# A change to a kernel

A Trainium2 kernel in raw Bass. Each change is traced through the code before it is run; then its result is given, and at the end why.

## The inputs

The reference program's inputs, by name, type and shape:

~~~text
L0_attn_x: float32 [16, 512, 128]
L0_attn_context: float32 [2, 256, 128]
L0_attn_Wqkvu: float32 [512, 128]
L0_attn_bqkvu: float32 [512]
L0_attn_Wout: float32 [128, 128]
L0_attn_bout: float32 [128]
L0_attn_theta: float32 [16, 1, 8]
L0_attn_ln_w: float32 [128]
L0_attn_ln_b: float32 [128]
L0_ffn_gate_weight: float32 [16, 128]
L0_ffn_We_gate: float32 [16, 128, 64]
L0_ffn_We_up: float32 [16, 128, 64]
L0_ffn_We_down: float32 [16, 64, 128]
L0_ffn_Ws_gate: float32 [128, 128]
L0_ffn_Ws_up: float32 [128, 128]
L0_ffn_Ws_down: float32 [128, 128]
L1_attn_ln_scale: float32 [128]
L1_attn_ln_bias: float32 [128]
L1_attn_wq: float32 [128, 128]
L1_attn_wk: float32 [128, 128]
L1_attn_wv: float32 [128, 128]
L1_ffn_w1: float32 [128, 512]
L1_ffn_b1: float32 [512]
L1_ffn_w2: float32 [512, 128]
L1_ffn_b2: float32 [128]
~~~

## The kernel

This version passes the check below. Parts that the changes do not touch are left out, as marked.

~~~python
from contextlib import ExitStack
import numpy as np
import concourse.bass as bass
from concourse import mybir
F32 = mybir.dt.float32
F32R = mybir.dt.float32r
ALU = mybir.AluOpType
ACT = mybir.ActivationFunctionType
AX = mybir.AxisListType
P = 128
NB = 16
N = 512
T = N // P
D = 128
H, DH = 16, 8
E = 16
I_E = 64
TE = E * I_E // P
NT = TE + 1
FT = 4
GRP = 4
HG = H // GRP
# ... lines 23 to 29 left out
    def __init__(self, sem, per, pre=0):
        self.sem, self.per, self.pre = sem, per, pre
    def at(self, i, n):
        return i * self.per + (self.pre + n)
class Chain:
    def __init__(self, eng, sem):
        self.eng, self.sem, self.n = eng, sem, 0
    def step(self, ins):
        ins.then_inc(self.sem, 1)
        self.n += 1
    def settle(self, but=0):
        self.eng.wait_ge(self.sem, self.n - but)
MAX_ROW = 3 * DH
ATT, MLP = "att", "mlp"
SIDE = [ATT, MLP, ATT, MLP]
SIDE_BATCH = [0, 1, 1, 0]
MAIN_BATCH = [1, 1, 0, 0]
NM = len(SIDE)
# ... lines 48 to 59 stand in the diff
            return ctx.enter_context(nc.sbuf_tensor(name, shape, dt))
        def ps(name, shape):
            return ctx.enter_context(nc.psum_tensor(name, shape, F32))
        def sig(name, per, pre=0):
            return Signal(ctx.enter_context(nc.semaphore(name)), per, pre)
# ... lines 65 to 88 left out
        hit = sb("hit", [P, T, E])
        first = sb("first", [P, T, E])
        second = sb("second", [P, T, E])
        rest = sb("rest", [P, T, E])
        share = sb("share", [P, T, E])
        m1 = sb("m1", [P, T, 1])
# ... lines 95 to 105 stand in the diff
        kc = sb("kc", [P, 2, T, D])
        qa = sb("qa", [P, T, P])
# ... lines 108 to 116 left out
        on = sb("on", [P, T, D])
        og = sb("og", [P, T, D])
# ... lines 119 to 126 stand in the diff
        x_loaded = [sig(f"x_loaded{p}", 16) for p in range(2)]
        stored = [sig(f"stored{p}", 16, 16) for p in range(2)]
        mv_ready = sig("mv_ready", NM, 1)
        rstd_ready = sig("rstd_ready", NM, 1)
        z_ready = sig("z_ready", NM, 1)
        zT_ready = sig("zT_ready", NM, 1)
# ... lines 133 to 136 left out
        lg_ready = sig("lg_ready", NM, 1)
        score_ready = sig("score_ready", NM, 1)
        comb_ready = sig("comb_ready", NM, 1)
        combT_ready = sig("combT_ready", NM, 1)
        cT_ready = sig("cT_ready", NM, 1)
        gate_ready = sig("gate_ready", NT * NM, NT)
# ... lines 143 to 149 stand in the diff
        side_done = sig("side_done", NM, 1)
        smv_ready = sig("smv_ready", NM)
        srstd_ready = sig("srstd_ready", NM)
        sz_ready = sig("sz_ready", NM)
        szT_ready = sig("szT_ready", NM)
        xhs_ready = sig("xhs_ready", NM)
        xls_ready = sig("xls_ready", NM)
        xb_ready = sig("xb_ready", NM)
# ... lines 158 to 172 left out
        mv2_ready = sig("mv2_ready", N_ATT)
        rstd2_ready = sig("rstd2_ready", N_ATT)
# ... lines 175 to 186 stand in the diff
        @block.sync
        def _(sp):
            for p in range(2):
                sp.dma_start(xin[p][:], xd[p]).then_inc(x_loaded[p].sem, 16)
            for p in range(2):
                sp.dma_start(xo[p][:, 0, :], ident_dram).then_inc(stored[p].sem, 16)
            def store(i, m):
                p = SIDE_BATCH[m]
                sp.wait_ge(side_done.sem, side_done.at(i, m + 1))
                sp.dma_start(md[i * 2 + (PAD - p)], xo[p][:]).then_inc(stored[p].sem, 16)
            def load(i, m, batch):
# ... lines 198 to 216 stand in the diff
                sp.wait_ge(x_loaded[p].sem, 16 * (turns + 1 - p))
                sp.wait_ge(stored[p].sem, 16 * (turns + 1 + p))
        @block.gpsimd
        def _(pool):
# ... lines 221 to 226 left out
            def scale_offset(scale, off, tmp, mean_var, ready, value, done):
# ... lines 228 to 234 left out
                nc.gpsimd.tensor_scalar(off[:], off[:], -1.0, None, ALU.mult).then_inc(done.sem, 1)
            def main_normalise(q, i):
                rsqrt(rstd[:, :, 0], vpe, mv, mv_ready, mv_ready.at(i, q + 1), rstd_ready)
                pool.wait_ge(rstd_ready.sem, rstd_ready.at(i, q + 1))
                own.step(nc.gpsimd.tensor_tensor(z[:], source(q)[:], mv[:, :, 0:1].broadcast_to([P, T, D]),
# ... lines 240 to 247 stand in the diff
            main_normalise(-1, 0)
# ... lines 249 to 256 stand in the diff
                        nc.gpsimd.tensor_tensor(kc[:, 1], kvu[:, :, 0:D], w["sin_t"][:],
                                                ALU.mult).then_inc(ks_ready.sem, 1)
                        pool.wait_ge(qa_ready.sem, qa_ready.at(i, a + 1))
                        own.step(nc.gpsimd.tensor_tensor(qc[:, 0], qa[:], w["cos_c"][:], ALU.mult))
                        nc.gpsimd.tensor_tensor(qc[:, 1], qa[:], w["sin_c"][:], ALU.mult).then_inc(qc_ready.sem, 1)
                        pool.wait_ge(kvu_out.sem, kvu_out.at(i, T * (a + 1)))
                        own.step(nc.gpsimd.tensor_tensor(uw[:], kvu[:, :, 2 * D:], w["lnw"][:], ALU.mult))
                        own.step(nc.gpsimd.tensor_tensor(ub[:], kvu[:, :, 2 * D:], w["lnb"][:], ALU.mult))
                        scale_offset(rstd2, off2, vpe2, mv2, mv2_ready, mv2_ready.at(i, a + 1), rstd2_ready)
                        pool.wait_ge(on_ready.sem, on_ready.at(i, a + 1))
# ... lines 267 to 273 stand in the diff
                act.wait_ge(zT_ready.sem, zT_ready.at(i, q + 1))
                nc.scalar.activation(xh[q % 2][:], Z[:], ACT.Copy).then_inc(xh_ready.sem, 1)
            def logits_half(q, i):
                act.wait_ge(logits_ready.sem, logits_ready.at(i, q + 1))
                nc.scalar.activation(lb[:], Z[:, :, E:2 * E], ACT.Copy).then_inc(lb_ready.sem, 1)
# ... lines 279 to 284 stand in the diff
                                               scale=scale[:, t:t + 1])
                return ins
# ... lines 287 to 292 left out
            def side_high(i, k):
                act.wait_ge(szT_ready.sem, szT_ready.at(i, k + 1))
                nc.scalar.activation(xhs[:], S[0][:], ACT.Copy).then_inc(xhs_ready.sem, 1)
            def hidden(m, k, i):
                act.wait_ge(hid_mm.sem, hid_mm.at(i, FT * nth(m) + k + 1))
                nc.scalar.activation(hs[k % 2][:], S[1][:], ACT.Relu,
                                     bias=w["b1"][:, k:k + 1]).then_inc(hid_ready.sem, 1)
            def slot(m, i, side, prepare):
# ... lines 301 to 317 stand in the diff
                        a = nth(m)
                        if n == 4:
                            act.wait_ge(kvu_out.sem, kvu_out.at(i, T * (a + 1)))
                            nc.scalar.activation(kvu[:, :, 0:D], kvu[:, :, 0:D], ACT.Silu).then_inc(ka_ready.sem, 1)
                            act.wait_ge(q_mm.sem, q_mm.at(i, a + 1))
                            nc.scalar.activation(qa[:], S[1][:], ACT.Silu, bias=w["bq"][:]).then_inc(qa_ready.sem, 1)
                        if n == 7:
                            out_normalise(a, i)
                    elif side == MLP:
# ... lines 327 to 341 stand in the diff
                    slot(m, i, SIDE[m], True)
            slot(0, turns, None, False)
            side_normalise(1, turns, 0)
            side_high(turns, 0)
            for k in range(FT):
                hidden(1, k, turns)
        @block.vector
        def _(dve):
            own = Chain(dve, dve_own)
            def step(ins):
                own.step(ins)
            def parts(src, st):
                for t in range(T):
                    ins = nc.vector.bn_stats(st[:, t], src[:, t])
                step(ins)
            def total(st, m, done):
                own.settle()
                nc.vector.memset(nudge[:], 0.0)
                for t in range(T):
                    ins = nc.vector.bn_aggr(m[:, t], st[:, t])
                ins.then_inc(done.sem, 1)
            def statistics(src, st, m, done):
                parts(src, st)
                total(st, m, done)
            def main_stats(q, i):
                if q % 2 == 1:
                    p = MAIN_BATCH[q]
                    dve.wait_ge(x_loaded[p].sem, x_loaded[p].at(i, 32 if q == 3 else 16))
                elif q == 0:
                    dve.wait_ge(main_done.sem, main_done.at(i, -1))
                else:
                    dve.wait_ge(side_done.sem, side_done.at(i, q - 1))
                statistics(source(q), stats, mv, mv_ready)
            def main_low(q, i):
                dve.wait_ge(xh_ready.sem, xh_ready.at(i, q + 1))
                nc.vector.tensor_tensor(xl[q % 2][:], Z[:], xh[q % 2][:], ALU.subtract).then_inc(xl_ready.sem, 1)
            def logits(q, i):
                dve.wait_ge(lb_ready.sem, lb_ready.at(i, q + 1))
                nc.vector.tensor_tensor(lg[:], Z[:, :, 0:E], lb[:], ALU.add).then_inc(lg_ready.sem, 1)
# ... lines 381 to 403 left out
            def routing_next(q, i):
# ... lines 405 to 418 left out
                step(nc.vector.tensor_tensor(share[:], sc[:], wide(den), ALU.mult))
            def routing_weights(q, i):
# ... lines 421 to 450 stand in the diff
                                               op0=ALU.mult, op1=ALU.add).then_inc(main_done.sem, 1)
            def side_parts(m, i):
                dve.wait_ge(main_done.sem, main_done.at(i, m))
                parts(xw[SIDE_BATCH[m]], stats_s)
            def side_low(i, k):
                dve.wait_ge(xhs_ready.sem, xhs_ready.at(i, k + 1))
                nc.vector.tensor_tensor(xls[:], S[0][:], xhs[:], ALU.subtract).then_inc(xls_ready.sem, 1)
            def mlp_residual(p, i):
                dve.wait_ge(stored[p].sem, stored[p].at(i, 0))
                nc.vector.scalar_tensor_tensor(out=xo[p][:], in0=S[0][:], scalar=0.5, in1=xb[:],
                                               op0=ALU.mult, op1=ALU.add).then_inc(side_done.sem, 1)
            def side_residual(m, i):
                p = SIDE_BATCH[m]
                dve.wait_ge(side_mm.sem, side_mm.at(i, m + 1))
                dve.wait_ge(xb_ready.sem, xb_ready.at(i, m + 1))
# ... lines 466 to 469 left out
            def last_residual():
                dve.wait_ge(side_mm.sem, side_mm.at(turns, 1))
                dve.wait_ge(xb_ready.sem, xb_ready.at(turns, 1))
# ... lines 473 to 478 left out
            def turn_keys(a, i):
                dve.wait_ge(ka_ready.sem, ka_ready.at(i, a + 1))
                nc.vector.tensor_tensor(kc[:, 0], kvu[:, :, 0:D], w["cos_t"][:], ALU.mult).then_inc(kc_ready.sem, 1)
            def mask_heads(a, i):
                dve.wait_ge(kv_mm.sem, kv_mm.at(i, a + 1))
                nc.vector.tensor_tensor(kvm[:], S[0][:, 0:2], w["heads"][:], ALU.mult).then_inc(kvm_ready.sem, 1)
# ... lines 485 to 487 left out
            def slot(m, i, side, before, prepare):
                a, steps = nth(m), PREPARE[side or MLP]
                if side:
                    side_parts(m, i)
                for n in range(NT):
# ... lines 493 to 495 left out
                    if n == 0:
                        if side:
                            total(stats_s, mv_s, smv_ready)
                        if before == MLP:
                            side_residual(NM - 1 if m == 0 else m - 1, i - 1 if m == 0 else i)
                    else:
# ... lines 502 to 507 stand in the diff
                        if n == 3:
                            kvu_bias(a, (0, 1), i)
# ... lines 510 to 512 left out
                        if n == 6:
                            out_stats(a, i)
# ... lines 515 to 522 stand in the diff
                            routing_scores(m + 1, i)
                        if n == steps["best"]:
                            routing_best(m + 1, i)
                        if n == steps["next"]:
# ... lines 527 to 535 stand in the diff
            slot(-1, 0, None, None, True)
            for i in range(turns):
                for m in range(NM):
                    slot(m, i, SIDE[m], SIDE[m - 1] if i + m > 0 else None, True)
            slot(0, turns, None, MLP, False)
            dve.wait_ge(main_done.sem, main_done.at(turns, 1))
            statistics(xw[SIDE_BATCH[1]], stats_s, mv_s, smv_ready)
            side_low(turns, 0)
            last_residual()
        @block.tensor
        def _(pe):
            def flat(t):
# ... lines 548 to 553 stand in the diff
            def logits(q, i):
                pe.wait_ge(xl_ready.sem, xl_ready.at(i, q + 1))
                for t in range(T):
                    pe.matmul(Z[:, t, 0:2 * E], xh[q % 2][:, t], w["router"][:], start=True, stop=False,
                              skip_group_check=True)
                    mm = pe.matmul(Z[:, t, 0:2 * E], xl[q % 2][:, t], w["router"][:], start=False, stop=True,
                                   skip_group_check=True)
                mm.then_inc(logits_ready.sem, 1)
            def product(bank, wh, wl, high, low):
                pe.matmul(flat(bank), wh, flat(high), start=True, stop=False)
                pe.matmul(flat(bank), wl, flat(high), start=False, stop=False)
                return pe.matmul(flat(bank), wh, flat(low), start=False, stop=True)
            def down(bank, hid, wd, first):
                for t in range(T):
                    mm = pe.matmul(bank[:, t], hid[:, t], wd, start=(first and t == 0), stop=True,
                                   skip_group_check=True)
                return mm
            def moe_down(m, n, i):
                if n == 0:
                    pe.wait_ge(main_done.sem, main_done.at(i, m))
                    pe.wait_ge(up_used.sem, up_used.at(i, NT * m + 1))
# ... lines 575 to 594 stand in the diff
                for t in range(T):
                    mm = pe.transpose(S[0][:, t], zs[:, t], w["ident"][:])
                mm.then_inc(szT_ready.sem, 1)
            def side_input(i, k):
                pe.wait_ge(xls_ready.sem, xls_ready.at(i, k + 1))
            def hidden(m, k, i):
                if k > 0:
                    pe.wait_ge(hid_ready.sem, hid_ready.at(i, FT * nth(m) + k))
                product(S[1], w["w1h"][:, k], w["w1l"][:, k], xhs, xls).then_inc(hid_mm.sem, 1)
            def mlp_down(m, k, i):
                pe.wait_ge(hid_ready.sem, hid_ready.at(i, FT * nth(m) + k + 1))
                mm = down(S[0], hs[k % 2], w["w2"][:, k], k == 0)
                if k == FT - 1:
                    mm.then_inc(side_mm.sem, 1)
# ... lines 609 to 617 left out
            def queries(a, i):
                pe.wait_ge(kvu_out.sem, kvu_out.at(i, T * a + 3))
                product(S[1], w["wqh"][:], w["wql"][:], xhs, xls).then_inc(q_mm.sem, 1)
            def keys_values(a, i):
                pe.wait_ge(kc_ready.sem, kc_ready.at(i, a + 1))
                pe.wait_ge(ks_ready.sem, ks_ready.at(i, a + 1))
                for c in range(2):
                    for t in range(T):
                        mm = pe.matmul(S[0][:, c], kc[:, c, t], kvu[:, t, D:2 * D], start=(t == 0),
                                       stop=(t == T - 1), skip_group_check=True)
                mm.then_inc(kv_mm.sem, 1)
            def attend(a, i):
                pe.wait_ge(qc_ready.sem, qc_ready.at(i, a + 1))
                pe.wait_ge(kvm_ready.sem, kvm_ready.at(i, a + 1))
                for t in range(T):
                    for c in range(2):
                        mm = pe.matmul(S[1][:, t], qc[:, c, t], kvm[:, c], start=(c == 0), stop=(c == 1),
                                       skip_group_check=True)
                mm.then_inc(o_mm.sem, 1)
            def out_transposes(a, i):
                pe.wait_ge(og_ready.sem, og_ready.at(i, a + 1))
                for t in range(T):
                    mm = pe.transpose(S[0][:, t], og[:, t], w["ident"][:])
                mm.then_inc(oT_mm.sem, 1)
            def slot(m, i, side, prepare):
                g0, a, steps = NT * m, nth(m), PREPARE[side or MLP]
                high, low = xh[m % 2], xl[m % 2]
                pe.wait_ge(xl_ready.sem, xl_ready.at(i, m + 1))
                for n in range(NT):
# ... lines 647 to 666 stand in the diff
                        if n == 3:
                            kvu_product(m, (0, 1), i)
# ... lines 669 to 677 left out
                    if prepare and n == steps["transpose"]:
                        main_transposes(m + 1, i)
                    if prepare and n == steps["logits"]:
# ... lines 681 to 686 stand in the diff
                        if n == 5:
                            keys_values(a, i)
# ... lines 689 to 694 stand in the diff
                    slot(m, i, SIDE[m], True)
            slot(0, turns, None, False)
            side_transposes(turns, 0)
            side_input(turns, 0)
# ... lines 699 to 723 left out
def build_back(nc, weights, mid_dram, out_dram, staged_dram, tail_dram, batches):
    w = weights
    with ExitStack() as ctx:
        def sb(name, shape, dt=F32):
            return ctx.enter_context(nc.sbuf_tensor("b_" + name, shape, dt))
        def ps(name, shape=(P, T, P)):
            return ctx.enter_context(nc.psum_tensor("b_" + name, list(shape), F32))
        def sig(name, per):
            return Signal(ctx.enter_context(nc.semaphore("b_" + name)), per)
# ... lines 733 to 761 left out
        PV = ps("PV")
# ... lines 763 to 781 left out
        preset = ctx.enter_context(nc.semaphore("b_preset"))
# ... lines 783 to 788 left out
        dve_own = ctx.enter_context(nc.semaphore("b_dve_own"))
        pool_own = ctx.enter_context(nc.semaphore("b_pool_own"))
        md = mid_dram.rearrange("b (p t) d -> b p t d", p=P)
        od = out_dram.rearrange("b (p t) d -> b p t d", p=P)
        class Batch:
# ... lines 794 to 803 left out
            def number(self):
                return self.turn * 2 + self.off
            def at(self, signal, n):
                return self.turn * (2 * signal.per) + (self.off * signal.per + n)
# ... lines 808 to 822 left out
        def _(sp):
# ... lines 824 to 826 left out
            def stage_batch(B):
                if not B.exists:
                    return
                sp.wait_ge(khi_ready.sem, B.at(khi_ready, 1))
# ... lines 831 to 833 left out
                sp.wait_ge(klo_ready.sem, B.at(klo_ready, 1))
                stage(B, 0, klo, 2)
                sp.wait_ge(qhi_ready.sem, B.at(qhi_ready, 1))
                stage(B, 1, qhi, 0)
                stage(B, 1, qhi, 2)
                sp.wait_ge(qlo_ready.sem, B.at(qlo_ready, 1))
                stage(B, 1, qlo, 1)
                if B.first:
                    sp.wait_ge(preset, 64)
            def free_strips(B, g):
                if not B.first:
                    sp.wait_ge(made["st"].sem, B.at(made["st"], HG * T * (g + 1) - UNITS))
# ... lines 846 to 854 left out
            def shift(C, g):
                if not C.exists:
                    return
                sp.wait_ge(used["nm"].sem, C.at(used["nm"], g + 1))
# ... lines 859 to 861 left out
            def batch_steps(B):
                nxt, prv, ahead = B + 1, B + -1, B + 2
                if ahead.exists:
                    if B.exists:
                        sp.wait_ge(xx_ready.sem, B.at(xx_ready, 1))
                    p = ahead.parity
                    sp.dma_start(x[p][:], md[ahead.number + PAD]).then_inc(loaded[p].sem, 16)
# ... lines 869 to 872 left out
                if nxt.exists:
                    sp.wait_ge(staged.sem, nxt.at(staged, 16 * 6))
# ... lines 875 to 879 left out
                if prv.exists:
                    p = prv.parity
                    sp.wait_ge(used["y"].sem, prv.at(used["y"], 2))
                    sp.dma_start(od[prv.number], res[p][:]).then_inc(stored[p].sem, 16)
            for p in range(2):
                for which in range(2):
                    sp.dma_start(staged_dram[p, which][:, MAX_ROW:, :], tail_dram[which]).then_inc(preset, 16)
            program(batch_steps)
            for p in range(2):
                sp.wait_ge(stored[p].sem, 16 * (batches // 2))
        @block.gpsimd
        def _(pool):
# ... lines 892 to 906 left out
            def low_part(lo, whole, hi, name, done, C):
                pool.wait_ge(used[name].sem, C.at(used[name], 1))
                nc.gpsimd.tensor_tensor(lo[:], whole[:], hi[:], ALU.subtract).then_inc(done.sem, 1)
# ... lines 910 to 1011 left out
        def _(dve):
# ... lines 1013 to 1017 left out
            def total(k):
# ... lines 1019 to 1021 left out
                for t in range(T):
                    ins = nc.vector.bn_aggr(mv[:, t], st[:, t])
                ins.then_inc(mv_ready[k].sem, 1)
            def small(B, rel, name, n):
# ... lines 1026 to 1030 left out
                if name == "xt":
                    dve.wait_ge(xh_ready.sem, C.at(xh_ready, 1))
                    nc.vector.tensor_tensor(xl[:], m[:], xh[:], ALU.subtract).then_inc(used["xt"].sem, 1)
                elif name == "ot":
# ... lines 1035 to 1042 left out
                    nc.vector.tensor_tensor(
                        osum[:, :, n * HG * DH:(n + 1) * HG * DH].rearrange("p t (j e) -> p t j e", j=HG),
                        o[:, :, :, 0:DH], rden[:].broadcast_to([P, T, HG, DH]), ALU.mult).then_inc(used["ot"].sem, 1)
                elif name == "y":
# ... lines 1047 to 1051 left out
                    nc.vector.scalar_tensor_tensor(out=res[p][:, half], in0=m[:, 0:2], scalar=0.5, in1=xfb[:, half],
                                                   op0=ALU.mult, op1=ALU.add).then_inc(used["y"].sem, 1)
            def side(B, k):
# ... lines 1055 to 1111 left out
        def _(pe):
            def flat(t):
                return t[:].rearrange("p a b -> p (a b)")
            def product(bank, wh, wl, a, b):
                pe.matmul(flat(bank), wh, flat(a), start=True, stop=False)
                pe.matmul(flat(bank), wl, flat(a), start=False, stop=False)
                return pe.matmul(flat(bank), wh, flat(b), start=False, stop=True)
# ... lines 1119 to 1130 left out
            def small(B, rel, name, n):
# ... lines 1132 to 1139 left out
                if name in ("kp", "qp"):
                    pe.wait_ge(used["xt"].sem, C.at(used["xt"], 1))
                    r = "wk" if name == "kp" else "wq1"
                    mm = product(m, w[r + "h"][:], w[r + "l"][:], xh, xl)
                elif name == "xt":
                    pe.wait_ge(xn_ready.sem, C.at(xn_ready, 1))
                    for t in range(T):
                        mm = pe.transpose(m[:, t], xn[:, t], w["ident"][:])
                elif name == "ft":
                    pe.wait_ge(zf_ready.sem, C.at(zf_ready, 1))
                    for t in range(T):
                        mm = pe.transpose(m[:, t], zf[:, t], w["ident"][:])
                elif name == "v":
                    pe.wait_ge(used["xt"].sem, C.at(used["xt"], 1))
                    for t in range(T):
                        pe.matmul(m[:, t], xh[:, t], w["wvh"][:], start=True, stop=False, skip_group_check=True)
                        pe.matmul(m[:, t], xh[:, t], w["wvl"][:], start=False, stop=False, skip_group_check=True)
                        mm = pe.matmul(m[:, t], xl[:, t], w["wvh"][:], start=False, stop=True,
                                       skip_group_check=True)
                elif name == "nm":
                    pe.wait_ge(used["mx"].sem, C.at(used["mx"], (n + 1) * HG * T))
                    mm = pe.transpose(m[0:32, 0], nm[n % 2][:], w["ident"][:])
                elif name == "ot":
                    pe.wait_ge(pv_out.sem, C.at(pv_out, n + 1))
                    for t in range(T):
                        mm = pe.transpose(m[:, t], oTs[n % 2][:, t], w["ident"][:])
                elif name == "y":
                    pe.wait_ge(used["g"].sem, C.at(used["g"], FT))
                    for t in range(2):
                        for f in range(FT):
                            mm = pe.matmul(m[:, t], hid[f][:, 2 * n + t], w["w2"][:, f], start=(f == 0),
                                           stop=(f == FT - 1), skip_group_check=True)
                else:
                    pe.wait_ge(fl_ready.sem, C.at(fl_ready, 1))
                    mm = product(m, w["w1h"][:, n], w["w1l"][:, n], fh, fl)
                mm.then_inc(made[name].sem, 1)
            def scores(B, k, j):
# ... lines 1177 to 1196 left out
            def weighted(B, k):
# ... lines 1198 to 1206 left out
                for j in range(HG):
                    mm = pe.matmul(flat(PV)[rows_of(j)], va[B.parity][:, kt, g * HG + j], pr[k % 2][:, j],
                                   start=(kt == 0), stop=(kt == T - 1), skip_group_check=True)
                mm.then_inc(pv_mm.sem, 1)
# ... lines 1211 to 1225 left out
def build_weights(nc, front, back, a):
    w, wanted = {}, {}
    def sb(name, shape, dt=F32):
        wanted[name] = (shape, dt)
# ... lines 1230 to 1250 left out
    parts = {
        "router": (None, None),
        "wg": [P, NT, P], "wu": [P, NT, P], "wq": [P, P], "wkvu": [P, 3 * D], "w1": [P, FT, P],
# ... lines 1254 to 1260 stand in the diff
            sb(name + "l", shape, F32R)
    for name in ("cos_t", "sin_t", "cos_c", "sin_c"):
        sb(name, [P, T, P])
    for scope, keep in ((back, True), (front, False)):
        for name, (shape, dt) in wanted.items():
            if (name in BACK_WEIGHTS) == keep:
                w[name] = scope.enter_context(nc.sbuf_tensor("w_" + name, shape, dt))
    with ExitStack() as tmp:
        def scratch(name, shape, dt=F32):
# ... lines 1270 to 1276 stand in the diff
        angle = {f: scratch("angle_" + f, [P, T, P]) for f in ("sin", "cos")}
        turned = {f: tmp.enter_context(nc.psum_tensor("t_turned_" + f, [P, T, P], F32)) for f in angle}
        def sem(name):
            return tmp.enter_context(nc.semaphore("w_" + name))
        group = {
            "tables": [(theta_t[:], a["theta_t"]), (pos_t[:], a["c_pos_t"]), (w["ident"][:], plain["ident"][1])],
# ... lines 1283 to 1290 stand in the diff
            "down": [(w["wd"][:, 0], a["Ws_down"]),
                     (w["wd"][:, 1:], a["We_down"].rearrange("(n e) i h -> (e i) n h", e=2))],
            "plain": [(w[n][:], src) for n, (_, src) in plain.items() if n != "ident"],
# ... lines 1294 to 1299 left out
        def load(eng, g):
            for dst, src in group[g]:
                eng.dma_start(dst, src).then_inc(loaded[g], 16)
        def wait_loads(eng, g):
            eng.wait_ge(loaded[g], 16 * len(group[g]))
# ... lines 1305 to 1308 left out
        def low_parts(eng, ops, which):
            for k in which:
                whole, high, low = halves[k]
                eng.wait_ge(high_ready, k + 1)
                ops.tensor_tensor(low, whole, high, ALU.subtract)
        @block.sync
        def _(sp):
            for g in ("tables", "others", "plain"):
                load(sp, g)
            for g in ("down", "plain"):
                wait_loads(sp, g)
# ... lines 1320 to 1327 left out
        def _(dve):
# ... lines 1329 to 1332 left out
            for f, quarter in (("sin", 0.0), ("cos", 0.25)):
# ... lines 1334 to 1342 left out
                for part in TWO_PI:
                    own.settle()
                    own.step(nc.vector.scalar_tensor_tensor(out=r[:], in0=turns_[:], scalar=-part, in1=src[:],
                                                            op0=ALU.mult, op1=ALU.add))
                    src = r
                own.settle()
                own.step(nc.vector.tensor_scalar(r[:], r[:], float(quarter * 2 * np.pi), PI_32,
                                                 ALU.add, ALU.min))
# ... lines 1351 to 1357 stand in the diff
        @block.scalar
        def _(act):
            load(act, "moe")
            load(act, "down")
            wait_loads(act, "moe")
            for k, (whole, high, _) in enumerate(halves):
                if k == first_others:
                    wait_loads(act, "others")
                nc.scalar.activation(high, whole, ACT.Copy).then_inc(high_ready, 1)
# ... lines 1367 to 1373 left out
        def _(pe):
            wait_loads(pe, "tables")
            for n, f in enumerate(angle):
                pe.wait_ge(table_ready, n + 1)
                for t in range(T):
                    mm = pe.transpose(turned[f][:, t], w[f + "_t"][:, t], w["ident"][:])
                mm.then_inc(turned_ready, 1)
    return w
def lay_out(inputs):
# ... lines 1383 to 1395 left out
    return {
# ... lines 1397 to 1405 left out
        "b1": np.asarray(inputs["L1_ffn_b1"]).reshape(FT, P).T, "b2": rows(inputs["L1_ffn_b2"]),
        "lns": rows(inputs["L1_attn_ln_scale"]), "lnsb": rows(inputs["L1_attn_ln_bias"]),
        "wv": inputs["L1_attn_wv"],
        "wq1": inputs["L1_attn_wq"], "wk": inputs["L1_attn_wk"],
        "theta_t": rows(theta), "c_pos_t": np.broadcast_to(pos[:, :, None], (P, T, P)),
# ... lines 1411 to 1418 stand in the diff
    import concourse.bacc as bacc
    from concourse.bass_utils import run_bass_kernel_spmd
    nc = bacc.Bacc("TRN2", target_bir_lowering=False, num_devices=1)
    arrays, args = {}, {}
    for name, a in lay_out(inputs).items():
        a = np.ascontiguousarray(a)
        arrays[f"in_{name}"] = a
        args[name] = nc.dram_tensor(f"in_{name}", a.shape, mybir.dt.from_np(a.dtype), kind="ExternalInput").ap()
# ... lines 1427 to 1438 stand in the diff
~~~

## The check

Each version is built for the chip and then run in the instruction-level simulator with its race detector on. The run must end, and the outputs must be finite and agree with the reference within bounds. A version can fail by a data race, a semaphore race, a deadlock, NaN or inf, wrong values, a read of memory that it has not written, or a refusal by the build. The simulator fills memory that was never written with NaN and refuses most reads of bytes that still belong to an earlier tile.

## Change 1, to the kernel above

~~~diff
--- before.py
+++ after.py
@@ -48,12 +48,12 @@
 N_ATT, N_MLP = SIDE.count(ATT), SIDE.count(MLP)
 PAD = 2
 PREPARE = {
-    MLP: {"statistics": 2, "transpose": 4, "low": 4, "logits": 5, "scores": 6, "best": 6, "next": 7, "weights": 8},
-    ATT: {"statistics": 1, "transpose": 3, "low": 3, "logits": 4, "scores": 5, "best": 6, "next": 7, "weights": 8},
+    MLP: {"statistics": 1, "transpose": 3, "low": 3, "logits": 4, "scores": 6, "best": 6, "next": 7, "weights": 7},
+    ATT: {"statistics": None, "transpose": 2, "low": 2, "logits": 3, "scores": 5, "best": 6, "next": 7, "weights": 7},
 }
 def nth(m):
     return SIDE[:m].count(SIDE[m])
-def build_front(nc, weights, x_dram, mid_dram, ident_dram, turns):
+def build_front(nc, weights, x_dram, mid_dram, ident_dram, spread_dram, turns):
     w = weights
     with ExitStack() as ctx:
         def sb(name, shape, dt=F32):
@@ -95,11 +95,10 @@
         m2 = sb("m2", [P, T, 1])
         r1 = sb("r1", [P, T, 1])
         den = sb("den", [P, T, 1])
-        comb = sb("comb", [P, T, E])
-        comb2 = sb("comb2", [P, T, P])
-        combh = sb("combh", [P, T, E], F32R)
-        cT = [sb(f"cT{p}", [P, T, P], F32R) for p in range(2)]
-        sbuf_s = [sb(f"s{p}", [P, T, P]) for p in range(2)]
+        comb = sb("comb", [P, T, P])
+        cT = [sb(f"cT{p}", [E, T, P]) for p in range(2)]
+        cw = [sb(f"cw{p}", [P, TE, T, P]) for p in range(2)]
+        sbuf_s = [sb(f"s{p}", [P, T, P]) for p in range(3)]
         su = [sb(f"su{k}", [P, T, P]) for k in range(2)]
         h = [sb(f"h{k}", [P, T, P]) for k in range(3)]
         kvu = sb("kvu", [P, T, 3 * D])
@@ -119,8 +118,7 @@
         oT = sb("oT", [P, T, P])
         hs = [sb(f"hs{k}", [P, T, P]) for k in range(2)]
         G = [ps(f"G{k}", [P, T, P]) for k in range(2)]
-        U = ps("U", [P, T, P])
-        C = ps("C", [P, T, P])
+        U = [ps(f"U{k}", [P, T, P]) for k in range(2)]
         Y = ps("Y", [P, T, P])
         Z = ps("Z", [P, T, P])
         S = [ps(f"S{k}", [P, T, P]) for k in range(2)]
@@ -143,7 +141,6 @@
         act_done = sig("act_done", NT * NM, NT)
         up_ready = sig("up_ready", NT * NM, NT)
         up_used = sig("up_used", NT * NM, NT)
-        weight_ready = sig("weight_ready", TE * NM, TE)
         h_ready = sig("h_ready", TE * NM, TE)
         down_done = sig("down_done", NT * NM, NT)
         main_done = sig("main_done", NM, 2)
@@ -175,12 +172,20 @@
         og_ready = sig("og_ready", N_ATT)
         oT_mm = sig("oT_mm", N_ATT)
         oT_ready = sig("oT_ready", N_ATT)
+        spread = [ctx.enter_context(nc.semaphore(f"spread{n}")) for n in range(TE)]
+        rows_out = ctx.enter_context(nc.semaphore("rows_out"))
         comb_cleared = ctx.enter_context(nc.semaphore("comb_cleared"))
         dve_own = ctx.enter_context(nc.semaphore("dve_own"))
         pool_own = ctx.enter_context(nc.semaphore("pool_own"))
         xd = x_dram.rearrange("b (p t) d -> b p t d", p=P)
         md = mid_dram.rearrange("b (p t) d -> b p t d", p=P)
         block = ctx.enter_context(nc.Block())
+        slots = NM * turns + 2
+        def number(m, i):
+            return NM * i + m + 1
+        def wait_for(eng, signal, i, n):
+            if signal.at(i, n) > 0:
+                eng.wait_ge(signal.sem, signal.at(i, n))
         def source(q):
             b = MAIN_BATCH[q % NM]
             return xin[b] if q % 2 == 1 else xw[b]
@@ -198,19 +203,32 @@
                 p = MAIN_BATCH[m]
                 sp.wait_ge(main_done.sem, main_done.at(i, m + 1))
                 sp.dma_start(xin[p][:], xd[batch]).then_inc(x_loaded[p].sem, 16)
+            def spread_weights(q, i):
+                k = number(q, i)
+                p = k % 2
+                sp.wait_ge(cT_ready.sem, cT_ready.at(i, q + 1))
+                if k >= 2:
+                    for n in range(TE):
+                        sp.wait_ge(spread[n], 32 * (k - 1))
+                sp.dma_start(spread_dram[p], cT[p][:].rearrange("e t p -> e (t p)")).then_inc(rows_out, 16)
+                if k >= 2:
+                    sp.wait_ge(h_ready.sem, TE * (k - 1))
+                sp.wait_ge(rows_out, 16 * (k + 1))
+                for n in range(TE):
+                    for e in range(2):
+                        sp.dma_start(cw[p][e * I_E:(e + 1) * I_E, n].rearrange("p t q -> p (t q)"),
+                                     spread_dram[p][2 * n + e:2 * n + e + 1].broadcast_to([I_E, N])
+                                     ).then_inc(spread[n], 16)
+            spread_weights(-1, 0)
+            spread_weights(0, 0)
             load(0, -1, 2)
-            if turns > 2:
-                for i in range(turns - 2):
-                    store(i, 1)
-                    load(i, 1, i * 2 + 3)
-                    store(i, 3)
-                    load(i, 3, i * 2 + 4)
-            store(turns - 2, 1)
-            load(turns - 2, 1, 2 * turns - 1)
-            store(turns - 2, 3)
-            load(turns - 2, 3, 2 * turns - 2)
-            store(turns - 1, 1)
-            store(turns - 1, 3)
+            for i in range(turns):
+                for m in range(NM):
+                    spread_weights(m + 1, i)
+                    if m % 2 == 1:
+                        store(i, m)
+                        if i < turns - 1:
+                            load(i, m, min(i * 2 + 3 + m // 2, 2 * turns - 1 - m // 2))
             sp.wait_ge(side_done.sem, side_done.at(turns, 1))
             sp.dma_start(md[2 * turns - 1 + PAD], xo[1][:]).then_inc(stored[1].sem, 16)
             for p in range(2):
@@ -240,8 +258,9 @@
                                                  ALU.subtract))
                 own.settle()
                 nc.gpsimd.tensor_tensor(z[:], z[:], rstd[:].broadcast_to([P, T, D]), ALU.mult).then_inc(z_ready.sem, 1)
-            def side_start(m, i, k):
+            def side_start(i, k):
                 scale_offset(rstd_s, off_s, vpe_s, mv_s, smv_ready, smv_ready.at(i, k + 1), srstd_ready)
+            def side_bias(m, i, k):
                 pool.wait_ge(side_done.sem, side_done.at(i, k))
                 bias = w["bout"] if SIDE[m] == ATT else w["b2h"]
                 nc.gpsimd.tensor_tensor(xb[:], xw[SIDE_BATCH[m]][:], bias[:], ALU.add).then_inc(xb_ready.sem, 1)
@@ -249,8 +268,13 @@
             main_normalise(0, 0)
             for i in range(turns):
                 for m in range(NM):
-                    side_start(m, i, m)
-                    main_normalise(m + 1, i)
+                    if SIDE[m] == ATT:
+                        main_normalise(m + 1, i)
+                        side_start(i, m)
+                    else:
+                        side_start(i, m)
+                        main_normalise(m + 1, i)
+                    side_bias(m, i, m)
                     if SIDE[m] == ATT:
                         a = nth(m)
                         pool.wait_ge(ka_ready.sem, ka_ready.at(i, a + 1))
@@ -267,7 +291,8 @@
                         own.step(nc.gpsimd.tensor_tensor(og[:], on[:], uw[:], ALU.mult))
                         own.settle()
                         nc.gpsimd.tensor_tensor(og[:], og[:], ub[:], ALU.add).then_inc(og_ready.sem, 1)
-            side_start(1, turns, 0)
+            side_start(turns, 0)
+            side_bias(1, turns, 0)
         @block.scalar
         def _(act):
             def main_high(q, i):
@@ -279,6 +304,12 @@
             def scores(q, i):
                 act.wait_ge(lg_ready.sem, lg_ready.at(i, q + 1))
                 nc.scalar.activation(en[:], lg[:], ACT.Exp, scale=-1.0).then_inc(score_ready.sem, 1)
+            def weight_rows(q, i):
+                k = number(q, i)
+                act.wait_ge(combT_ready.sem, combT_ready.at(i, q + 1))
+                if k >= 2:
+                    act.wait_ge(rows_out, 16 * (k - 1))
+                nc.scalar.activation(cT[k % 2][:], Z[0:E], ACT.Copy).then_inc(cT_ready.sem, 1)
             def normalise(out, src, scale, off):
                 for t in range(T):
                     ins = nc.scalar.activation(out[:, t], src[:, t], ACT.Identity, bias=off[:, t:t + 1],
@@ -301,17 +332,15 @@
                 g0, steps = NT * m, PREPARE[side or MLP]
                 for n in range(NT):
                     act.wait_ge(gate_ready.sem, gate_ready.at(i, g0 + n + 1))
-                    if n >= 2:
-                        act.wait_ge(up_used.sem, up_used.at(i, g0 + n - 1))
-                    nc.scalar.activation(sbuf_s[n % 2][:], G[n % 2][:], ACT.Silu).then_inc(act_done.sem, 1)
-                    if n == 0:
-                        act.wait_ge(combT_ready.sem, combT_ready.at(i, m + 1))
-                        nc.scalar.activation(cT[m % 2][:], Z[:], ACT.Copy).then_inc(cT_ready.sem, 1)
+                    wait_for(act, up_used, i, g0 + n - 2)
+                    nc.scalar.activation(sbuf_s[n % 3][:], G[n % 2][:], ACT.Silu).then_inc(act_done.sem, 1)
                     if n == 0 and side == MLP:
                         act.wait_ge(oT_mm.sem, oT_mm.at(i, nth(m - 1) + 1))
                         nc.scalar.activation(oT[:], S[0][:], ACT.Copy).then_inc(oT_ready.sem, 1)
                     if n == 1 and side:
                         side_normalise(m, i, m)
+                    if prepare and n == steps["transpose"]:
+                        main_high(m + 1, i)
                     if n == 2 and side:
                         side_high(i, m)
                     if side == ATT:
@@ -327,15 +356,16 @@
                         if 3 <= n < 3 + FT:
                             hidden(m, n - 3, i)
                     if prepare:
-                        if n == steps["transpose"]:
-                            main_high(m + 1, i)
                         if n == steps["logits"]:
                             logits_half(m + 1, i)
                         if n == steps["logits"] + 1:
                             scores(m + 1, i)
+                        if n == steps["weights"] + 1:
+                            weight_rows(m + 1, i)
             main_high(-1, 0)
             logits_half(-1, 0)
             scores(-1, 0)
+            weight_rows(-1, 0)
             slot(-1, 0, None, True)
             for i in range(turns):
                 for m in range(NM):
@@ -421,30 +451,24 @@
                 own.settle(1)
                 step(nc.vector.tensor_tensor(first[:], first[:], second[:], ALU.add))
                 own.settle()
-                step(nc.vector.tensor_tensor(comb[:], first[:], share[:], ALU.mult))
-                own.settle()
-                step(nc.vector.tensor_copy(combh[:], comb[:]))
-                own.settle()
-                step(nc.vector.tensor_copy(comb2[:, :, 0:E], combh[:]))
-                nc.vector.tensor_tensor(comb2[:, :, E:2 * E], comb[:], combh[:],
-                                        ALU.subtract).then_inc(comb_ready.sem, 1)
+                wait_for(dve, combT_ready, i, q)
+                nc.vector.tensor_tensor(comb[:, :, 0:E], first[:], share[:], ALU.mult).then_inc(comb_ready.sem, 1)
             def activated(m, n, i):
-                g0, c0 = NT * m, TE * m
+                g0 = NT * m
+                s, out = sbuf_s[n % 3], h[0] if n == 0 else su[n % 2]
+                if n > 0:
+                    wait_for(dve, h_ready, i, TE * m + max(n - 2, 0))
                 dve.wait_ge(act_done.sem, act_done.at(i, g0 + n + 1))
                 dve.wait_ge(up_ready.sem, up_ready.at(i, g0 + n + 1))
-                if n >= 3:
-                    dve.wait_ge(h_ready.sem, h_ready.at(i, c0 + n - 2))
-                elif c0 + n > 2:
-                    dve.wait_ge(h_ready.sem, h_ready.at(i, c0))
-                out = h[0] if n == 0 else su[n % 2]
-                nc.vector.tensor_tensor(out[:], U[:], sbuf_s[n % 2][:], ALU.mult).then_inc(up_used.sem, 1)
+                ins = nc.vector.tensor_tensor(out[:], U[n % 2][:], s[:], ALU.mult)
+                ins.then_inc(up_used.sem, 1)
             def routed(m, n, i):
-                g0, c0 = NT * m, TE * m
+                g0, k = NT * m, number(m, i)
                 dve.wait_ge(up_used.sem, up_used.at(i, g0 + n + 1))
-                dve.wait_ge(weight_ready.sem, weight_ready.at(i, c0 + n))
+                dve.wait_ge(spread[n - 1], 32 * (k + 1))
                 if n >= 3:
                     dve.wait_ge(down_done.sem, down_done.at(i, g0 + n - 2))
-                nc.vector.tensor_tensor(h[n % 3][:], C[:], su[n % 2][:], ALU.mult).then_inc(h_ready.sem, 1)
+                nc.vector.tensor_tensor(h[n % 3][:], su[n % 2][:], cw[k % 2][:, n - 1], ALU.mult).then_inc(h_ready.sem, 1)
             def main_residual(m, i):
                 dve.wait_ge(down_done.sem, down_done.at(i, NT * (m + 1)))
                 nc.vector.scalar_tensor_tensor(out=xw[MAIN_BATCH[m]][:], in0=Y[:], scalar=0.5, in1=source(m)[:],
@@ -502,6 +526,8 @@
                         routed(m, n, i)
                     if n == 1 and before == ATT:
                         side_residual(m - 1, i)
+                    if prepare and n == steps["low"]:
+                        main_low(m + 1, i)
                     if n == 2 and side:
                         side_low(i, m)
                     if side == ATT:
@@ -515,8 +541,6 @@
                     if prepare:
                         if n == steps["statistics"]:
                             main_stats(m + 1, i)
-                        if n == steps["low"]:
-                            main_low(m + 1, i)
                         if n == steps["logits"]:
                             logits(m + 1, i)
                         if n == steps["scores"]:
@@ -527,9 +551,13 @@
                             routing_next(m + 1, i)
                         if n == steps["weights"]:
                             routing_weights(m + 1, i)
+                if prepare and side != ATT and not (m == NM - 1 and i == turns - 1):
+                    main_stats((m + 2) % NM, i + (m + 2) // NM)
+                if side:
+                    dve.wait_ge(xb_ready.sem, xb_ready.at(i, m + 1))
                 main_residual(m, i)
             nc.vector.memset(xw[1][:], 0.0).then_inc(main_done.sem, 1)
-            nc.vector.memset(comb2[:, :, 2 * E:], 0.0).then_inc(comb_cleared, 1)
+            nc.vector.memset(comb[:, :, E:], 0.0).then_inc(comb_cleared, 1)
             nc.vector.memset(nudge[:], 0.0).then_inc(side_done.sem, 1)
             for f in (main_stats, main_low, logits, routing_scores, routing_best, routing_next, routing_weights):
                 f(-1, 0)
@@ -548,6 +576,7 @@
                 return t[:].rearrange("p a b -> p (a b)")
             def main_transposes(q, i):
                 pe.wait_ge(z_ready.sem, z_ready.at(i, q + 1))
+                wait_for(pe, cT_ready, i, q)
                 for t in range(T):
                     mm = pe.transpose(Z[:, t], z[:, t], w["ident"][:])
                 mm.then_inc(zT_ready.sem, 1)
@@ -575,20 +604,13 @@
                 else:
                     pe.wait_ge(h_ready.sem, h_ready.at(i, TE * m + n))
                 down(Y, h[n % 3], w["wd"][:, n], n == 0).then_inc(down_done.sem, 1)
-            def comb_transposes(m, i):
-                if m < 0:
+            def comb_transposes(q, i):
+                if number(q, i) == 0:
                     pe.wait_ge(comb_cleared, 1)
-                pe.wait_ge(comb_ready.sem, comb_ready.at(i, m + 1))
+                pe.wait_ge(comb_ready.sem, comb_ready.at(i, q + 1))
                 for t in range(T):
-                    mm = pe.transpose(Z[:, t], comb2[:, t], w["ident"][:])
+                    mm = pe.transpose(Z[:, t], comb[:, t], w["ident"][:])
                 mm.then_inc(combT_ready.sem, 1)
-            def routing_weights(m, n, i):
-                if n == 1:
-                    pe.wait_ge(cT_ready.sem, cT_ready.at(i, m + 1))
-                else:
-                    pe.wait_ge(h_ready.sem, h_ready.at(i, TE * m + n - 1))
-                pe.matmul(flat(C), w["pairs"][:, n - 1], flat(cT[m % 2]), start=True,
-                          stop=True).then_inc(weight_ready.sem, 1)
             def side_transposes(i, k):
                 pe.wait_ge(side_done.sem, side_done.at(i, k))
                 pe.wait_ge(sz_ready.sem, sz_ready.at(i, k + 1))
@@ -647,20 +669,16 @@
                     if n >= 2:
                         pe.wait_ge(act_done.sem, act_done.at(i, g0 + n - 1))
                     product(G[n % 2], w["wgh"][:, n], w["wgl"][:, n], high, low).then_inc(gate_ready.sem, 1)
-                    if n >= 1:
-                        pe.wait_ge(up_used.sem, up_used.at(i, g0 + n))
-                    product(U, w["wuh"][:, n], w["wul"][:, n], high, low).then_inc(up_ready.sem, 1)
-                    if n == 0:
-                        comb_transposes(m, i)
-                        if side == MLP:
-                            out_transposes(nth(m - 1), i)
-                    else:
-                        routing_weights(m, n, i)
+                    if n >= 2:
+                        pe.wait_ge(up_used.sem, up_used.at(i, g0 + n - 1))
+                    product(U[n % 2], w["wuh"][:, n], w["wul"][:, n], high, low).then_inc(up_ready.sem, 1)
+                    if prepare and n == steps["weights"] + 1:
+                        comb_transposes(m + 1, i)
+                    if n == 0 and side == MLP:
+                        out_transposes(nth(m - 1), i)
                     if n == 1 and side == MLP:
                         pe.wait_ge(oT_ready.sem, oT_ready.at(i, nth(m - 1) + 1))
                         down(S[1], oT, w["wout"][:], True).then_inc(side_mm.sem, 1)
-                    if n == 2 and side:
-                        side_transposes(i, m)
                     if n == 3 and side:
                         side_input(i, m)
                     if side == ATT:
@@ -681,6 +699,8 @@
                         logits(m + 1, i)
                     if n >= 1:
                         moe_down(m, n - 1, i)
+                    if n == 2 and side:
+                        side_transposes(i, m)
                     if side == ATT:
                         if n == 4:
                             queries(a, i)
@@ -689,6 +709,7 @@
                 moe_down(m, NT - 1, i)
             main_transposes(-1, 0)
             logits(-1, 0)
+            comb_transposes(-1, 0)
             slot(-1, 0, None, True)
             for i in range(turns):
                 for m in range(NM):
@@ -1254,7 +1275,6 @@
         "wq1": [P, D], "wk": [P, D], "wv": [P, D],
     }
     sb("router", [P, 2 * E], F32R)
-    sb("pairs", [P, TE, P], F32R)
     for name, shape in parts.items():
         if name != "router":
             sb(name + "h", shape, F32R)
@@ -1270,7 +1290,6 @@
             return tmp.enter_context(nc.sbuf_tensor("t_" + name, shape, dt))
         raw = {name: scratch(name, shape) for name, shape in parts.items() if name != "router"}
         router = scratch("router", [P, E])
-        pairs = scratch("pairs", [P, TE, P])
         theta_t = scratch("theta_t", [P, T, P])
         pos_t = scratch("pos_t", [P, T, P])
         turns_ = scratch("turns", [P, T, P])
@@ -1283,8 +1302,7 @@
             "moe": [(router[:], a["gate_t"]),
                     (raw["wg"][:, 0], a["Ws_gate"]), (raw["wg"][:, 1:], a["we_gate_t"]),
                     (raw["wu"][:, 0], a["Ws_up"]), (raw["wu"][:, 1:], a["we_up_t"])],
-            "others": [(pairs[:], a["c_pairs"]),
-                       (raw["wq"][:], a["wqkvu_t"][:, 0:D]), (raw["wkvu"][:], a["wqkvu_t"][:, D:]),
+            "others": [(raw["wq"][:], a["wqkvu_t"][:, 0:D]), (raw["wkvu"][:], a["wqkvu_t"][:, D:]),
                        (raw["w1"][:], a["w1"].rearrange("h (n w) -> h n w", n=FT)),
                        (raw["wq1"][:], a["wq1"]), (raw["wk"][:], a["wk"]),
                        (raw["wv"][:], a["wv"])],
@@ -1351,7 +1369,6 @@
                 own.settle()
                 nc.vector.tensor_scalar(r[:], r[:], -PI_32, None, ALU.max).then_inc(angle_ready, 1)
             wait_loads(dve, "others")
-            nc.vector.tensor_copy(w["pairs"][:], pairs[:])
             low_parts(dve, nc.vector, range(first_dve, len(halves)))
             wait_loads(dve, "plain")
             nc.vector.tensor_scalar(w["b2h"][:], w["b2h"][:], 0.5, None, ALU.mult)
@@ -1411,8 +1428,6 @@
         "c_ident": np.eye(P, dtype=f),
         "c_ramp": np.broadcast_to(np.arange(E, 0, -1, dtype=f), (P, T, E)),
         "c_heads": np.broadcast_to((head[:, None] == head[None, :]).astype(f)[:, None], (P, 2, D)),
-        "c_pairs": ((np.arange(P)[:, None, None] < 2 * E) & (np.arange(P)[:, None, None] % E == 2 * np.arange(TE)[None, :, None]
-                    + (np.arange(P) // I_E)[None, None, :])).astype(f),
         "c_tail": tail,
     }
 def kernel(**inputs):
@@ -1427,12 +1442,13 @@
     shape = arrays["in_x"].shape
     assert shape == (NB, N, D)
     mid = nc.dram_tensor("mid", (PAD + NB, N, D), F32, kind="Internal").ap()
+    spread = nc.dram_tensor("spread", (2, E, N), F32, kind="Internal").ap()
     staging = nc.dram_tensor("staging", (2, 2, H, 32, N), F32, kind="Internal").ap()
     out = nc.dram_tensor("out", shape, F32, kind="ExternalOutput").ap()
     with ExitStack() as back:
         with ExitStack() as front:
             w = build_weights(nc, front, back, args)
-            build_front(nc, w, args["x"], mid, args["c_ident"], NB // 2)
+            build_front(nc, w, args["x"], mid, args["c_ident"], spread, NB // 2)
         build_back(nc, w, mid, out, staging, args["c_tail"], NB)
     r = run_bass_kernel_spmd(nc, [arrays], core_ids=[0])
     return r.results[0]["out"]
~~~

### Trace

1. Diff inventory.
- PREPARE: routing stages move earlier, `weights` goes to n=7, and ATT has no `statistics`.
- SBUF: `comb` becomes [P,T,P]; `comb2`, `combh` and `pairs` go; `cT` becomes [E,T,P] F32; new `cw` x2; `sbuf_s` has 3 buffers.
- PSUM: U and C become U[0], U[1], so the bank count is equal.
- Semaphores: `weight_ready` goes; `spread[0..7]` and `rows_out` arrive.
- SP: `spread_weights`, and one store/load loop.
- Pool: `side_start` is split from `side_bias`, and ATT order changes.
- ACT: `weight_rows`, a third `sbuf_s`, `main_high` earlier.
- DVE: `comb` write, `activated`, `routed`, early `main_stats`, an `xb_ready` wait.
- PE: U double-buffered, `comb_transposes` at n=8, `side_transposes` after `moe_down`.
- Setup and DRAM: `pairs` removed, `spread` (2,E,N) added.

2. Constants. TE=8, NT=9, NM=4. `number(-1,0)=0`, `number(0,0)=1`. Slot k runs n=0..8. `steps["weights"] + 1` = 8, which is in range for both kinds of slot.

3. Gate and up buffers. ACT writes `sbuf_s[n % 3]` after `up_used.at(i, g0 + n - 2)`, the count of use n-3. At n=0 this is the previous slot's n=6, also index 0. PE writes U[n%2] for n>=2 after the count of n-2. For n=0,1, `moe_down(m-1, 8)` waited on `h_ready` of n=8, behind DVE's own `up_used` wait. That covers both U banks. Closed.

4. `su` and `h`. For n=1 and 2 the wait is `max(n - 2, 0)`, every product of the slot before; for n=8 it is the count of `routed(6)`, the last reader of `su[0]`. `h[n%3]` keeps its `down_done` wait. Closed.

5. Bank Z. Are its uses serial? Transposes give `zT_ready`; ACT reads and gives `xh_ready`; DVE reads and gives `xl_ready`; logits follow. Then ACT reads (`lb_ready`), DVE reads, and `comb_ready` precedes the comb transposes. ACT copies Z[0:E] and raises `cT_ready`. The next `main_transposes(q)` waits for `cT_ready.at(i, q)`, the copy of q-1. `comb` itself waits for `combT_ready.at(i, q)`. Its upper columns are zeroed under `comb_cleared`. Closed.

6. Early statistics. Slot -1 runs `main_stats(0,0)` at n=1 and `main_stats(1,0)` at the end. Is `mv` overwritten while Pool reads it? `main_low(0)` at n=3 stands between, and `xh_ready` follows z, the transposes and Pool's read. Slot 1 does q=2 at n=1 and q=3 at the end; slot 3 does q=4, then (1, i+1). Each has a `main_low` between. For q=2, `side_residual(0)` comes earlier in the same n=1, so `side_done.at(i,1)` can be met. Closed.

7. SP deadlock. `main_stats(3,i)` needs `x_loaded[0]` at 16i+32, from `load(i-1,3)`, behind `store(i-1,3)`, whose `side_done` 4i+1 comes in slot 0 of turn i. `main_stats(1,i+1)` needs `load(i,1)`, behind side_done 4i+3 in slot 2. Both precede the slot that waits. With turns=8, loads in turn 6 take batches 15 (m=1) and 14 (m=3), the old order. No cycle.

8. Pool. ATT runs `main_normalise(m+1)` first, and its statistics are from the slot before. `main_residual(1)` overwrites xw[1], which `side_bias(1)` reads; the added `xb_ready` wait guards this. Pool reaches `side_bias` after waits that DVE satisfies at n=0 and n=1. Closed.

9. Operands and rows. ACT reads 16 partitions of PSUM and writes SBUF. Rows 2n+e go to partitions 64e..64e+63, matching the `(e i)` layout of `wd`. DVE's product takes SBUF operands starting at partition 0. Slot k uses `cw[k % 2]`, and set k writes it. Net SBUF growth is about 27 KiB; the total cannot be formed from printed lines.

10. `rows_out`. SP issues one row DMA and waits `16 * (k + 1)` before the next. Only one is in flight, so ACT's `16 * (k - 1)` is unambiguous. The buffer `cw[p]` waits for `h_ready >= TE * (k - 1)`; with pre=8 that covers slots 0..k-2. Closed.

11. `spread[n]`. Set k adds 32 to each. DVE waits `spread[n - 1] >= 32 * (k + 1)`. Can set k+1 be in flight while set k is still landing? SP for set k+1 waits `cT_ready`, then, if k+1>=2, only `32 * k`, which covers sets up to k-1. So any protection for set k must come through `cT_ready`. It follows `combT_ready`, then `comb_ready`, issued by DVE at n=7 of slot k. By then `routed(m,7)` has waited on spread[6], so spread[0..6] of set k are complete.

12. The last one, spread[7]. It is first waited on in `routed(m, 8)`, which DVE reaches at n=8, after `comb_ready` has gone out. PE's `comb_transposes` at n=8 precedes `moe_down(m,7)` and does not need `routed(8)`. ACT's `weight_rows` then raises `cT_ready` with no wait on `routed(8)`.

13. Real numbers, first trip. Set 0 issues two DMAs on spread[7], total 32. Set 1 has k=1, so both `if k >= 2` guards are skipped. It waits for `cT_ready` >= 2 and `rows_out` >= 32, and then issues two more on spread[7]. Meanwhile DVE in slot -1 may be before `wait_ge(spread[7], 32)`. Nothing orders set 0's two increments before set 1's. The value 32 can be reached by a mix of both sets. Then `cw[0][:, 7]` could be read before set 0 has landed.

14. Does the queue close it? Both sets go through SP. The Trainium skill's DMA page says completion is not FIFO per issuing engine, and that two DMAs in flight sharing one semaphore let a wait pass early. It calls for one semaphore per in-flight slot. The row-DMA wait proves only the row write.

15. SP's own wait. At k=2 it waits `spread[7] >= 32`, guarding `spread_dram[0]` against the new row write. Set 1 is already in flight and set 0 on spread[7] was never proven complete, so this wait too can be met by a mix. In the middle, k=10, `32 * 9` is wanted with set 9 issued, and the same gap returns. In practice set 0 has had most of a slot to land, so values would likely be right; the defect is in the ordering.

16. Weighing. The PSUM banks, buffers, loads and early statistics close. The open place is spread[7], shared by consecutive sets without parity or a complete wait. It is a semaphore ordering fault present by construction from the first slot, with the data race on `cw` behind it. Whether the detector treats DMAs of one queue as ordered is the remaining doubt. The forecast is a semaphore race.

Verdict before the run: it fails with a semaphore race (chance of passing: 40 in 100).

### Result

The version passed the check. It also gave the right result on a Trainium2 chip.

## Why change 1 passed

A near version failed with a data race:

~~~text
RaceCondition: Single-core race (core 0)
WRITE(xw1) without proper synchronization with prior op READ(xw1) which is Pool instruction #53, but this WRITE is only synchronized with Pool instructions through #52.
Prior Instruction I-1278 :  PL TensorTensor wait:S[side_done]>=2 out=[dt.float32@xb_set:[[512, 128], [1, 512]]] in=[dt.float32@xw1_set:[[512, 128], [1, 512]], dt.float32@w_b2h_set:[[512, 128], [1, 512]]] op=AluOpType.add  update:S[xb_ready]++1
[cut]
~~~

From that version to this one:

~~~diff
--- before.py
+++ after.py
@@ -554,4 +554,6 @@
                 if prepare and side != ATT and not (m == NM - 1 and i == turns - 1):
                     main_stats((m + 2) % NM, i + (m + 2) // NM)
+                if side:
+                    dve.wait_ge(xb_ready.sem, xb_ready.at(i, m + 1))
                 main_residual(m, i)
             nc.vector.memset(xw[1][:], 0.0).then_inc(main_done.sem, 1)
~~~

The easiest place to break is `side_bias`. It now runs after `main_normalise(m + 1, i)` on Pool, and it reads `xw[SIDE_BATCH[m]]`. In the MLP slots (m=1 and 3) `SIDE_BATCH` equals `MAIN_BATCH`, so `main_residual` overwrites that same buffer at the slot's end.

DVE's link to Pool ran through `z_ready`, the transposes, `xh_ready` and `main_low`, which covers Pool only up to the normalised z. Before the change the `xb` add stood in `side_start`, ahead of `main_normalise`, so the same link covered it.

The near version lacked `dve.wait_ge(xb_ready.sem, xb_ready.at(i, m + 1))`. Its message fits: the Pool add reads xw1 and b2h and waits `side_done` >= 2, which is `at(0, 1)`, so m=1. It is Pool #53, while the write is synchronized through #52, likely the final z multiply. The message does not name the writer; it is likely `main_residual(1, 0)`. The added wait orders the add before it, and cannot hang: the add needs `side_done.at(i, m)`, which DVE raises by n=1.

The deciding rule, from the message and code, is that an overwrite needs a wait covering the last read on the other engine. The version passed in the simulator and, separately, gave the right result on the chip.

The trace in hindsight. The forecast was wrong in steps 11 and 13 to 16. Step 11 said that any protection for set k must come through `cT_ready`, and so left out SP's own `rows_out` wait, which step 10 had already named. Step 13 said nothing orders set 0's increments before set 1's, step 14 held that the row DMA "proves only the row write", and step 16 rested the forecast on both. But SP issues the row DMA after set 0's spread DMAs, and `sp.wait_ge(rows_out, 16 * (k + 1))` stands before set 1's. The Trainium skill's DMA page says each engine's increment is a strongly ordered write, landing after every earlier write from that engine. `cT` has 16 partitions and `spread_dram[p]` 16 rows, so likely all 16 engines take part. A full `rows_out` then proves set 0 landed, its `spread[7]` increments included. The page's non-FIFO warning concerns a later DMA on fewer engines. The same argument closes step 15 at k=10. That the race detector reasons this way is likely; no message shows it.

Step 8 did close the real risk with the `xb_ready` wait. Step 9's growth should be 30208 bytes, 29.5 KiB, not about 27.

To carry over. When a Pool read moves behind the instruction whose completion other engines wait on, check that a wait before the later overwrite still covers the read. Before calling a shared DMA semaphore racy, check whether an intervening awaited DMA of the same queue on all 16 engines, with its strongly ordered increments, already proves the earlier set landed.
